# A change to a kernel

A Trainium2 kernel in raw Bass. Each change is traced through the code before it is run; then its result is given, and at the end why.

## The inputs

The reference program's inputs, by name, type and shape:

~~~text
x: float32 [2, 1024, 256]
ctx_1024: float32 [2, 154, 256]
mask_SxS_bc0: bool [1024, 1024]
L0_xattn_Wq: float32 [256, 256]
L0_xattn_Wk: float32 [256, 256]
L0_xattn_Wv: float32 [256, 256]
L0_xattn_hist_W: float32 [256, 512]
L0_xattn_hist_b: float32 [512]
L0_xattn_hist_ln_g: float32 [512]
L0_xattn_hist_ln_b: float32 [512]
L0_xattn_ctx_W1: float32 [512, 128]
L0_xattn_ctx_b1: float32 [128]
L0_xattn_ctx_W2: float32 [128, 1]
L0_xattn_ctx_b2: float32 [1]
L0_xattn_kg_W1: float32 [512, 256]
L0_xattn_kg_b1: float32 [256]
L0_xattn_kg_ln_g: float32 [256]
L0_xattn_kg_ln_b: float32 [256]
L0_xattn_kg_W2: float32 [256, 144]
L0_xattn_kg_b2: float32 [144]
L0_xattn_proj_W: float32 [256, 256]
L0_xattn_proj_b: float32 [256]
L0_ffn_norm_w: float32 [256]
L0_ffn_w_macro: float32 [4, 256]
L0_ffn_w_micro: float32 [4, 2, 256]
L0_ffn_w1: float32 [8, 512, 256]
L0_ffn_w2: float32 [8, 256, 512]
~~~

## The kernel

This version passes the check below. Parts that the changes do not touch are left out, as marked.

~~~python
from contextlib import ExitStack
import concourse.bass as bass
from concourse import mybir
ALU = mybir.AluOpType
ACT = mybir.ActivationFunctionType
F32 = mybir.dt.float32
F32R = mybir.dt.float32r
BF16 = mybir.dt.bfloat16
X = mybir.AxisListType.X
P = 128
B, T, D = 2, 1024, 256
H, HD = 16, 16
DC = D // P
NT = B * T // P
TB = T // P
LPAD, RPAD = 3, 1
W = LPAD + T + RPAD
# ... lines 18 to 20 left out
UH = 8
NU = 2 * B
GH = 4
NG = NU * UH // GH
QB = 512
NQB = T // QB
VW = HD + 1
KROWS = 3 * HD
MROW = 2 * KROWS
BIG = 1.0e30
E, F, GROUPS = 8, 512, 4
FC = F // P
NB = B * T // QB
# ... lines 34 to 44 left out
class Steps:
    def __init__(self, engine, sem):
        self.engine, self.sem, self.n = engine, sem, 0
    def mark(self, ins):
        ins.then_inc(self.sem, 1)
        self.n += 1
        return self.n
    def link(self, ins):
        self.mark(ins)
        self.engine.wait_ge(self.sem, self.n)
def qblock_items():
    return [(qb, kt) for qb in range(NQB) for kt in range((qb + 1) * QB // P)]
ITEMS = qblock_items()
NI = len(ITEMS)
HALF_SLOTS = 5
# ... lines 60 to 65 stand in the diff
    qs_d = nc.dram_tensor("q_parts_scratch", (2, NU, P, 3, T), F32, kind="Internal").ap()
    ks_d = nc.dram_tensor("k_parts_scratch", (2, NU, P, W), F32, kind="Internal").ap()
    ao_d = nc.dram_tensor("attn_scratch", (B * T, D), F32, kind="Internal").ap()
    qk_d = nc.dram_tensor("general_qk_scratch", (2, NU * P, W), F32, kind="Internal").ap()
    v_d = nc.dram_tensor("general_v_scratch", (B * H, P, TB, HD), F32, kind="Internal").ap()
    oh_d = nc.dram_tensor("general_out_scratch", (B * H, P, TB, HD), F32, kind="Internal").ap()
    x1_d = nc.dram_tensor("residual_scratch", (B * T, D), F32, kind="Internal").ap()
    with ExitStack() as whole:
        def sem(name):
            return whole.enter_context(nc.semaphore(name))
        def keep(name, shape, dt=F32):
            return whole.enter_context(nc.sbuf_tensor(name, shape, dt))
        ident = keep("ident", [P, P])
        vkeep = keep("vkeep", [P, NKEEP])
        ones = keep("ones", [P, 1])
        const_ready = sem("const_ready")
        vkeep_in = sem("vkeep_in")
        with ExitStack() as two:
            def sb2(name, shape, dt=F32):
                return two.enter_context(nc.sbuf_tensor(name, shape, dt))
            qT = sb2("qT", [P, NU, W])
            kT = sb2("kT", [P, NU, W])
            vaug = sb2("vaug", [P, NT * H * VW + 32])
# ... lines 89 to 108 stand in the diff
        x_sb = sb("x_sb", [P, NT, D])
        xnT = sb("xnT", [P, DC, NT * P])
        ctx_sb = sb("ctx_sb", [P, DC, NCT * S2])
        hist_w = sb("hist_w", [P, DC, CW])
# ... lines 113 to 136 left out
        mask_words = sb("mask_words", [P, TB, T // 4], mybir.dt.int32)
        causal = sb("causal", [P, 2 * T], BF16)
        differs = sb("differs", [P, T], BF16)
# ... lines 140 to 142 left out
        dve_steps, pool_steps = sem("dve_steps"), sem("pool_steps")
        x_in = [sem(f"x_in{i}") for i in range(4)]
        hist_in, cw_in, qkv_in, vrow_in = sem("hist_in"), sem("cw_in"), sem("qkv_in"), sem("vrow_in")
        pads_ready = sem("pads_ready")
        mask_in, causal_ready, diff_ready, flag_ready = (sem(n) for n in (
            "mask_in", "causal_ready", "diff_ready", "flag_ready"))
        xvar_ready, xstd_ready, xn_ready = sem("xvar_ready"), sem("xstd_ready"), sem("xn_ready")
# ... lines 150 to 158 stand in the diff
            a, b = VEC[name]
            return vrow[0:rows, a:b]
        @block.sync
        def _(sp):
            sp.dma_start(ctx_sb[:], ctxT.rearrange("(c p) s -> p c s", p=P)).then_inc(hist_in, 16)
            sp.dma_start(hist_w[:], hist_W.rearrange("(c p) n -> p c n", p=P)).then_inc(hist_in, 16)
            for n in range(4):
                src = x[n * 512:(n + 1) * 512, :].rearrange("(t p) d -> p t d", p=P)
                sp.dma_start(x_sb[:, 4 * n:4 * n + 4, :], src).then_inc(x_in[n], 16)
            sp.dma_start(vrow[:], vecs.partition_broadcast(P)).then_inc(vrow_in, 16)
            for w, dram in ((wq, Wq), (wk, Wk), (wv, Wv)):
                sp.dma_start(w[:], dram.rearrange("(c p) n -> p c n", p=P)).then_inc(qkv_in, 16)
# ... lines 171 to 176 stand in the diff
            for u in range(NU):
                b, half = divmod(u, 2)
                row = kern_d[b:b + 1, half * UH * TAPS:(half + 1) * UH * TAPS]
# ... lines 180 to 185 stand in the diff
            pool.wait_ge(pool_steps, 1)
            nc.gpsimd.affine_select(out=ident[:], in_=ident[:], compare_op=ALU.not_equal, fill=1.0, base=0,
                                    pattern=[[-1, P]], channel_multiplier=1).then_inc(const_ready, 1)
            nc.gpsimd.memset(ones[:], 1.0).then_inc(const_ready, 1)
            nc.gpsimd.memset(vaug[:], 1.0).then_inc(pads_ready, 1)
            for t in (qT, kT):
                nc.gpsimd.memset(t[:, :, 0:LPAD], 0.0).then_inc(pads_ready, 1)
                nc.gpsimd.memset(t[:, :, LPAD + T:W], 0.0).then_inc(pads_ready, 1)
            nc.gpsimd.memset(causal[:], 0.0).then_inc(pool_steps, 1)
# ... lines 195 to 200 stand in the diff
            done = [0]
            def take():
                i = done[0]
                done[0] += 1
                bank = banks[i % 4]
                item = ring[i]
                if i >= 4:
                    pe.wait_ge(work_free, i - 3)
                if item[0] == "xT":
                    _, c, n = item
                    pe.wait_ge(xn_ready, 4 * n + 4)
                    for k in range(4):
                        last = nc.tensor.transpose(bank[:, k * P:(k + 1) * P],
                                                   x_sb[:, 4 * n + k, c * P:(c + 1) * P], ident[:])
                elif item[0] == "qk":
                    _, which, u, blk = item
                    b, half = divmod(u, 2)
                    if i == 8:
                        pe.wait_ge(qkv_in, 48)
                        pe.wait_ge(work_free, 8)
                    t0 = b * T + blk * QB
                    for c in range(DC):
                        last = nc.tensor.matmul(bank[:], (wq, wk)[which][:, c, half * P:(half + 1) * P],
# ... lines 224 to 241 left out
            for t in range(NCT):
                for c in range(CW // P):
                    last = nc.tensor.transpose(cbank[t][:, c * S2:(c + 1) * S2], eh[:, t, c * P:(c + 1) * P],
                                               ident[0:S2, 0:S2])
# ... lines 246 to 256 left out
            for t in range(NCT):
                last = nc.tensor.matmul(cbank[1][0:1, t * S2:(t + 1) * S2], awc[:, t:t + 1],
                                        ident[0:S2, 0:S2], start=True, stop=True)
# ... lines 260 to 265 left out
            for t in range(NCT):
                b, part = divmod(t, 2)
# ... lines 268 to 271 left out
            for c in range(CW // P):
                for t in range(NCT):
                    b, part = divmod(t, 2)
# ... lines 275 to 297 left out
        def _(act):
            done = [0]
            def take():
# ... lines 301 to 307 left out
                elif item[0] == "qk":
                    _, which, u, blk = item
                    if i == 8:
                        act.wait_ge(pads_ready, 5)
# ... lines 312 to 316 left out
                ins.then_inc(work_free, 1)
# ... lines 318 to 348 left out
        def _(dve):
# ... lines 350 to 367 left out
            for t in range(NT):
                nc.vector.tensor_scalar(x_sb[:, t, :], x_sb[:, t, :], mv[:, t, 0:1], rstd[:, t:t + 1],
                                        ALU.subtract, ALU.mult).then_inc(xn_ready, 1)
# ... lines 371 to 390 left out
            for t in range(NCT):
                last = nc.vector.tensor_tensor(eh[:, t, :], eh[:, t, :], vec("hist_beta", S2), ALU.add)
                s.mark(last) if t < NCT - 1 else last.then_inc(ctx_dve, 1)
            compare_mask(0, 4)
            dve.wait_ge(ctx_pe, 2)
            for t in range(NCT):
                last = nc.vector.tensor_copy(ehT[:, t, :, :].rearrange("p c s -> p (c s)"), cbank[t][:, 0:CW // P * S2])
                s.mark(last) if t < NCT - 1 else last.then_inc(ctx_dve, 1)
# ... lines 399 to 412 left out
            nc.vector.tensor_tensor(awr[:], scores, aws[:, 0:B].unsqueeze(2).to_broadcast([1, B, 2 * S2]),
                                    ALU.subtract).then_inc(ctx_dve, 1)
            dve.wait_ge(flag_ready, 1)
            nc.vector.tensor_copy(mask_flag[:], cbank[0][0:1, 0:1]).then_inc(flag_ready, 1)
# ... lines 417 to 432 left out
            s.link(nc.vector.tensor_scalar(kg[:], kg[:], ks[:, 0:1], kstats[:, 7:8], ALU.subtract, ALU.mult))
# ... lines 434 to 439 left out
            nc.vector.tensor_tensor(kp[:], kp[:], ks[:, 0:H].unsqueeze(2).to_broadcast([B, H, TAPS]),
                                    ALU.subtract).then_inc(ctx_dve, 1)
# ... lines 442 to 448 left out
def newton(nc, s, r, v):
    with ExitStack() as c:
        t = c.enter_context(nc.sbuf_tensor(f"newton{s.n}", [r.shape[0], r.shape[1]], F32))
        s.link(nc.vector.tensor_tensor(t[:], r, r, ALU.mult))
# ... lines 453 to 474 stand in the diff
        mx = sb("mx", [P, GH, TB + (T - QB) // P])
        nm = sb("nm", [P, GH, TB])
        mrow = sb("mrow", [GH * TB, P])
        e01 = sb("e01", [P, 2, 2, TB, GH])
        esum = sb("esum", [P, 2, TB, GH])
        vprev = sb("vprev", [P, TB, GH, HD])
        own = sb("own", [P, 2, TB, GH, HD])
        Pt = sb("Pt", [P, 2, GH, QB])
        oT = sb("oT", [P, 2, QB])
        rl = sb("rl", [P, 4, GH])
        num = sb("num", [P, 4, GH, HD])
        ao = sb("ao", [P, 2, 4, GH, HD])
        spair = [ctx.enter_context(nc.psum_tensor(f"spair{i}", [P, 2, QB], F32)) for i in range(2)]
# ... lines 488 to 494 stand in the diff
        dprod_ready = sem("dprod_ready")
        qhi_out, qlo_out, k_out = sem("qhi_out"), sem("qlo_out"), sem("k_out")
        kq1_in = [sem(f"kq1_in{i}") for i in range(2 * GH)]
        q2_in = [sem(f"q2_in{i}") for i in range(2)]
# ... lines 499 to 505 left out
        def ucol(t, u, t0, shift):
            return t[:, u, LPAD + t0 + shift:LPAD + t0 + shift + QB]
        def stage_ring(g):
            out = []
            nxt = g + 1
            if nxt < NG:
# ... lines 512 to 515 left out
                for n, c in enumerate(CHUNKS):
# ... lines 517 to 527 left out
        def stage_items(g, slot):
            return [it for s_, it in rings[g] if s_ == slot]
        flat = [it for g in range(-1, NG + 1) for s_ in range(NI + 1) for it in stage_items(g, s_)]
        ring_index = {it: n for n, it in enumerate(flat)}
        block = ctx.enter_context(nc.Block())
        @block.sync
        def _(sp):
            def write_parts(u):
                for half in range(2):
                    n = 2 * u + half
                    t0 = half * QB
                    sp.wait_ge(qhi_ready, n + 1)
# ... lines 540 to 547 stand in the diff
                u, h0 = g // 2, GH * (g % 2)
# ... lines 549 to 563 stand in the diff
                u, h0 = g // 2, GH * (g % 2)
                if g >= 1:
                    sp.wait_ge(s_full, 2 * (NI * (g - 1) + (QB // P if qb == 0 else NI)))
                sp.wait_ge(qlo_out, 32 * (u + 1))
                for h in range(GH):
                    r = HD * (h0 + h)
                    for part in range(2):
                        sp.dma_start(Q2[part * KROWS:(part + 1) * KROWS, qb, h, :].bitcast(F32),
                                     qs_d[1, u, r:r + HD, :, qb * QB:(qb + 1) * QB]).then_inc(q2_in[qb], 16)
            def load_vprev(g):
                b, h0 = g // 4, GH * (g % 4)
                if g >= 1:
                    sp.wait_ge(own_ready, 3 * g)
                for k in range(TB):
                    sp.dma_start(vprev[1:P, k, :, :],
                                 vaug_t[0:P - 1, b * TB + k, h0:h0 + GH, 0:HD]).then_inc(vprev_in, 16)
                    sp.dma_start(vprev[0:1, k, :, :],
                                 vaug_t[P - 1:P, b * TB + max(k - 1, 0), h0:h0 + GH, 0:HD]).then_inc(vprev_in, 16)
            def place_max(g):
                sp.wait_ge(ring_free, ring_index[("turn_m", g)] + 1)
                s0 = GH * (g % 2)
                sp.dma_start(Q1[MROW:MROW + 1, s0:s0 + GH, :].bitcast(F32), mrow[:]).then_inc(mrow_in, 16)
            def write_ao(g, qb):
                n = 2 * g + qb
                sp.wait_ge(ao_ready, n + 1)
                b, h0 = g // 4, GH * (g % 4)
                r0 = b * T + qb * QB
                dst = ao_d[r0:r0 + QB, h0 * HD:(h0 + GH) * HD].rearrange("(k p) d -> p k d", p=P)
# ... lines 592 to 613 left out
                    load_q2(g + 1, 1)
            write_ao(NG - 1, 1)
            for done in ao_out:
                sp.wait_ge(done, 16 * NG)
# ... lines 618 to 645 stand in the diff
                    t0 = half * QB
                    pool.wait_ge(taps_done, 2 * u + half + 1)
                    for kind, terms in enumerate((((qf[:, 0, :], -1), (q1a[:], 0), (q2a[:], 1)),
                                                  ((qf[:, 0, :], -2), (qf[:, 1, :], -1), (q2b[:], 0)))):
                        dp = dprod[:, kind, t0:t0 + QB]
                        s.mark(nc.gpsimd.tensor_tensor(dp, terms[0][0], ucol(kT, u, t0, terms[0][1]), ALU.mult))
                        s.link(nc.gpsimd.tensor_tensor(pa[:], terms[1][0], ucol(kT, u, t0, terms[1][1]), ALU.mult))
                        s.link(nc.gpsimd.tensor_tensor(dp, dp, pa[:], ALU.add))
                        s.link(nc.gpsimd.tensor_tensor(pa[:], terms[2][0], ucol(kT, u, t0, terms[2][1]), ALU.mult))
                        nc.gpsimd.tensor_tensor(dp, dp, pa[:], ALU.add).then_inc(dprod_ready, 1)
                        pool.wait_ge(dprod_ready, 2 * (2 * u + half) + kind + 1)
            def own_terms(g):
                b, h0, w = g // 4, GH * (g % 4), g % 2
# ... lines 659 to 661 left out
                e = [e01[:, w, k, :, :].unsqueeze(3).to_broadcast([P, TB, GH, HD]) for k in range(2)]
                nc.gpsimd.tensor_tensor(esum[:, w], e01[:, w, 0], e01[:, w, 1], ALU.add).then_inc(own_ready, 1)
                s.mark(nc.gpsimd.tensor_tensor(own[:, w], vaug_t[:, b * TB:(b + 1) * TB, h0:h0 + GH, 0:HD], e[0],
# ... lines 665 to 668 left out
                pool.wait_ge(pool_steps, s.n)
# ... lines 670 to 678 left out
        def _(act):
# ... lines 680 to 712 left out
                    if g % 2 == 0 and g // 2 + 1 < NU and i in (HALF_SLOTS - 2, 2 * HALF_SLOTS - 2):
                        round_q(2 * (g // 2 + 1) + i // HALF_SLOTS)
                if g + 1 < NG:
                    own_exps(g + 1)
# ... lines 717 to 723 stand in the diff
                if n >= 2:
                    pe.wait_ge(ring_free, n - 1)
                if it[0] == "diag":
                    u = it[1]
                    pe.wait_ge(dprod_ready, 4 * (u + 1))
                    for kind in range(2):
                        for k in range(TB):
                            col = (kind * TB + k) * UH
                            last = nc.tensor.matmul(bank[:, col:col + UH], dprod[:, kind, k * P:(k + 1) * P],
                                                    sumsel[:], start=True, stop=True)
                elif it[0] == "max":
# ... lines 735 to 741 stand in the diff
                    last = nc.tensor.matmul(bank[:, 0:hi - lo], Q1[0:MROW, slot, qt * P:(qt + 1) * P],
                                            K[0:MROW, slot, lo:hi], start=True, stop=not masked)
                    if masked:
                        o = ma - (qt * P - 2)
                        last = nc.tensor.matmul(bank[:, ma - lo:mb - lo], identb[:], mask_q[:, o:o + mb - ma],
                                                start=False, stop=True)
                elif it[0] == "turn_m":
                    g = it[1]
                    pe.wait_ge(nm_ready, g + 1)
                    last = nc.tensor.transpose(bank[0:GH * TB, 0:P], nm[:].rearrange("p h t -> p (h t)"), ident[:])
                else:
                    _, g, qb = it
                    pe.wait_ge(o_ready, 2 * g + qb + 1)
                    for k in range(4):
                        last = nc.tensor.transpose(bank[:, k * P:(k + 1) * P], oT[:, qb, k * P:(k + 1) * P], ident[:])
                last.then_inc(ring_full, 1)
            def scores(g, i, pair, ring_between):
# ... lines 759 to 769 left out
                for j in range(2):
# ... lines 771 to 773 left out
                    slot = GH * (g % 2) + h
# ... lines 775 to 777 left out
                    nc.tensor.matmul(bank[:, o:QB], K[:, slot, keys], Q1[:, slot, q0:q1], start=True, stop=False)
                    last = nc.tensor.matmul(bank[:, o:QB], K[0:MROW, slot, keys], Q2[:, qb, h, o:QB],
                                            start=False, stop=not masked)
                    if masked:
                        a, b_ = ma - qb * QB, mb - qb * QB
                        last = nc.tensor.matmul(bank[:, a:b_], identb[:], mask_k[:, ma - kt * P:mb - kt * P],
                                                start=False, stop=True)
                last.then_inc(s_full, 1)
            def weigh(g, i):
# ... lines 787 to 793 left out
                for h in range(GH):
                    c0 = (t * H + GH * (g % 4) + h) * VW
                    last = nc.tensor.matmul(pv[qb][32 * h:32 * h + 32, off:QB], vaug[:, c0:c0 + 32],
# ... lines 797 to 820 left out
        def _(dve):
            s = Steps(dve, dve_steps)
            def taps(n, steps):
                u, half = divmod(n, 2)
# ... lines 825 to 832 left out
                for step in steps:
# ... lines 834 to 836 left out
                    else:
                        src = mid[j][0] if i == 1 else mid[j][1]
# ... lines 839 to 841 left out
                        ins = nc.vector.scalar_tensor_tensor(dst, q[i], k[i][j], src, ALU.mult, ALU.add)
# ... lines 843 to 846 left out
            def low_parts(n):
# ... lines 848 to 850 left out
                nc.vector.tensor_tensor(qlo[:], qf[:], qhi[:].bitcast(F32), ALU.subtract).then_inc(qlo_ready, 1)
            def ring_give(it):
# ... lines 853 to 855 left out
                if it[0] == "diag":
                    ins = nc.vector.tensor_copy(d01[:].rearrange("p c t h -> p (c t h)"), bank[:, 0:2 * TB * UH])
                    ins.then_inc(ring_free, 1)
                    dve.wait_ge(ring_free, n + 1)
                    s.mark(nc.vector.tensor_scalar(d01[:, 1, 0, :], d01[:, 1, 0, :], first_neg[:, 0:1], None, ALU.add))
# ... lines 861 to 870 left out
                else:
# ... lines 872 to 880 left out
                    s.mark(nc.vector.tensor_tensor(rl[:], o[:, :, :, HD], esum[:, w, rows, :], ALU.add))
                    ins = nc.vector.tensor_tensor(num[:], o[:, :, :, 0:HD], own[:, w, rows, :, :], ALU.add)
# ... lines 883 to 885 left out
                    nc.vector.tensor_tensor(ao[:, m % 2], num[:], rl[:].unsqueeze(3).to_broadcast([P, 4, GH, HD]),
                                            ALU.mult).then_inc(ao_ready, 1)
            def finish_max(g):
# ... lines 889 to 893 left out
                hi = (T - QB) // P
# ... lines 895 to 900 left out
                nc.vector.tensor_scalar(nm[:].bitcast(F32R), mx[:, :, 0:TB], -1.0, None, ALU.mult).then_inc(nm_ready, 1)
                dve.wait_ge(nm_ready, g + 1)
                if g >= 2:
                    dve.wait_ge(own_ready, 3 * (g - 1))
# ... lines 905 to 911 stand in the diff
            for it in stage_items(-1, 0):
                ring_give(it)
            finish_max(0)
            for it in stage_items(-1, NI):
                ring_give(it)
            for g in range(NG):
                more = g % 2 == 0 and g // 2 + 1 < NU
                n0 = 2 * (g // 2 + 1)
                for i in range(NI):
                    items = stage_items(g, i)
                    half, third = divmod(i, HALF_SLOTS)
                    if i == NI - 1 and g + 1 < NG:
                        finish_max(g + 1)
                    for m in range(max(len(items), 3)):
                        for it in items[m:m + 1]:
                            ring_give(it)
                        if more and half < 2 and third < 3 and m < 3:
                            taps(n0 + half, [3 * third + m])
                    if more and half < 2 and third == HALF_SLOTS - 1:
                        low_parts(n0 + half)
            for it in stage_items(NG, 0):
                ring_give(it)
def general_attention(nc, sem, ident, qT, kT, vaug_t, mask, kern_d, qk_d, v_d, oh_d, ao_d):
    HEADS = B * H
    NP2 = NQB * TB
    with ExitStack() as ctx:
        def sb(name, shape, dt=F32):
            return ctx.enter_context(nc.sbuf_tensor(name, shape, dt))
        mask_words = sb("g_mask", [P, TB, T // 4], mybir.dt.int32)
        keep = sb("g_keep", [P, TB, T], BF16)
        drop = sb("g_drop", [P, TB, T], BF16)
        shift = sb("g_shift", [P, 3, P])
        corner = sb("g_corner", [P, 2, P])
        qh, kh = sb("g_q", [HD, T]), sb("g_k", [HD, T])
        vh = sb("g_v", [P, TB, HD])
        taps = sb("g_taps", [P, TAPS])
        band = sb("g_band", [P, 3, P])
        part = sb("g_part", [P, 3, P])
        edge = sb("g_edge", [P, 2, 3, P])
        s0 = sb("g_s0", [P, TB, T + 2])
        sc = sb("g_sc", [P, T])
        pr = sb("g_p", [P, T])
        prT = sb("g_pT", [P, TB, P])
        nmax, total = sb("g_nmax", [P, 1]), sb("g_total", [P, 1])
        oh = sb("g_oh", [P, TB, HD])
# ... lines 957 to 969 left out
        def _(sp):
            sp.dma_start(mask_words[:], mask.rearrange("(t p) k -> p t k", p=P)).then_inc(mask_in, 16)
            for n, t in enumerate((qT, kT)):
                sp.dma_start(qk_d[n].rearrange("(u p) t -> p u t", p=P), t[:]).then_inc(dumped, 16)
            for b in range(B):
                for h in range(H):
                    sp.dma_start(v_d[b * H + h], vaug_t[:, b * TB:(b + 1) * TB, h, 0:HD]).then_inc(dumped, 16)
# ... lines 977 to 979 left out
            with sp.Fori(0, HEADS) as i:
                row0 = sp.snap(i * HD)
                sp.wait_ge(o_free, i * TB + 1)
                for n, t in enumerate((qh, kh)):
                    sp.dma_start(t[:], qk_d[n, bass.ds(row0, HD), LPAD:LPAD + T]).then_inc(head_in, 16)
                sp.dma_start(vh[:], v_d[bass.ds(i, 1)].rearrange("o p t d -> (o p) t d")).then_inc(head_in, 16)
# ... lines 986 to 988 left out
                sp.dma_start(oh_d[bass.ds(i, 1)].rearrange("o p t d -> (o p) t d"), oh[:]).then_inc(head_out, 16)
# ... lines 990 to 996 left out
        def _(pool):
# ... lines 998 to 1000 left out
            for i in range(3):
                s.link(nc.gpsimd.affine_select(out=shift[:, i, :], in_=shift[:, i, :], compare_op=ALU.not_equal,
                                               fill=1.0, base=1 - i, pattern=[[-1, P]], channel_multiplier=1))
            for n, base in enumerate((1 - P, P - 1)):
                s.link(nc.gpsimd.affine_select(out=corner[:, n, :], in_=corner[:, n, :], compare_op=ALU.not_equal,
                                               fill=1.0, base=base, pattern=[[-1, P]], channel_multiplier=1))
# ... lines 1007 to 1051 left out
        def _(dve):
# ... lines 1053 to 1058 left out
            nc.vector.tensor_scalar(drop[:], mask_words[:].bitcast(mybir.dt.uint8), -BIG, None, ALU.mult).then_inc(masks_ready, 1)
# ... lines 1060 to 1062 left out
            with dve.Fori(0, HEADS) as i:
# ... lines 1064 to 1067 left out
                nc.vector.tensor_tensor(part[:], wide(shift[:, 1, :]), tap[1], ALU.mult).then_inc(steps, 1)
                dve.wait_ge(steps, i * NS + 2)
                nc.vector.tensor_tensor(band[:], band[:], part[:], ALU.add).then_inc(steps, 1)
                dve.wait_ge(steps, i * NS + 3)
                nc.vector.tensor_tensor(part[:], wide(shift[:, 2, :]), tap[2], ALU.mult).then_inc(steps, 1)
                dve.wait_ge(steps, i * NS + 4)
                nc.vector.tensor_tensor(band[:], band[:], part[:], ALU.add).then_inc(steps, 1)
# ... lines 1075 to 1081 left out
                for qt in range(TB):
# ... lines 1083 to 1096 left out
                    nc.vector.tensor_scalar(oh[:, qt, :], obank[:, 0:HD], spare[:, 0:1], None, ALU.mult).then_inc(o_free, 1)
def block3(nc, sem, ident, vkeep, x, ao_d, x1_d, proj_W, wrT, w1T, w2T, out):
# ... lines 1099 to 1105 left out
    with ExitStack() as ctx:
        def sb(name, shape, dt=F32):
            return ctx.enter_context(nc.sbuf_tensor(name, shape, dt))
# ... lines 1109 to 1119 left out
        both = sb("both", [P, DC, QB])
# ... lines 1121 to 1140 left out
        dve_steps, pool_steps = sem("dve_steps3"), sem("pool_steps3")
# ... lines 1142 to 1145 left out
        consts = sem("consts3")
# ... lines 1147 to 1169 left out
        index = {it: n for n, it in enumerate(order)}
# ... lines 1171 to 1177 left out
        def _(sp):
            for n in range(NB):
                sp.dma_start(z[:, BT * n:BT * n + BT, :],
                             x[n * QB:(n + 1) * QB, :].rearrange("(t p) d -> p t d", p=P)).then_inc(xz_in[n], 16)
                if n == 0:
                    sp.dma_start(rows, ao_d[0:QB, :].rearrange("(t p) d -> p t d", p=P)).then_inc(rows_in, 16)
# ... lines 1184 to 1194 left out
            for r in range(NR):
                sp.wait_ge(misc_free, index[("turn_c", r)] + 1)
                if r + 1 < NB:
                    n = r + 1
                    sp.dma_start(rows, ao_d[n * QB:(n + 1) * QB, :].rearrange("(t p) d -> p t d", p=P)).then_inc(rows_in, 16)
# ... lines 1200 to 1210 left out
        def _(pool):
# ... lines 1212 to 1216 left out
            pool.wait_ge(pool_steps, s.n)
            s.mark(nc.gpsimd.memset(minus_low[0:32, :], 0.0))
            for base in (0, 32):
                s.link(nc.gpsimd.affine_select(out=esel_f[:], in_=esel_f[:], compare_op=ALU.not_equal, fill=1.0,
                                               base=-base, pattern=[[-1, E]], channel_multiplier=1))
            nc.gpsimd.tensor_copy(esel[:], esel_f[:]).then_inc(consts, 1)
            for i, (w, e, c) in enumerate(pieces):
# ... lines 1224 to 1230 left out
                nc.gpsimd.tensor_tensor(to(lo), view(stage[:, i % 2, :]), to(hi).bitcast(F32),
                                        ALU.subtract).then_inc(wlo_done, 1)
# ... lines 1233 to 1236 left out
        def _(pe):
            def take(it):
# ... lines 1239 to 1248 left out
                elif kind == "proj":
                    _, n, half = it
                    pe.wait_ge(misc_free, index[("aoT", n, DC - 1)] + 1)
# ... lines 1252 to 1258 left out
                elif kind == "z":
                    _, r, half = it
# ... lines 1261 to 1271 left out
                elif kind == "logits":
                    r = it[1]
                    pe.wait_ge(misc_free, index[("x", r, DC - 1)] + 1)
# ... lines 1275 to 1279 left out
                elif kind == "turn_l":
                    r = it[1]
                    pe.wait_ge(misc_free, index[("logits", r)] + 1)
# ... lines 1283 to 1291 left out
            def spread(g):
# ... lines 1293 to 1295 left out
                if e == 0:
                    pe.wait_ge(misc_free, index[("turn_c", g // E)] + 1)
                nc.tensor.matmul(cb[:], esel[:, e:e + 1].to_broadcast([CR, P]), cs[:],
                                 start=True, stop=True).then_inc(cb_full, 1)
            def hidden(kk):
# ... lines 1301 to 1306 left out
                if k == 0:
                    pe.wait_ge(misc_free, index[("x", r, DC - 1)] + 1)
# ... lines 1309 to 1328 left out
            pe.wait_ge(consts, 1)
# ... lines 1330 to 1345 left out
        def _(act):
# ... lines 1347 to 1351 left out
            def steps_at(r, k):
# ... lines 1353 to 1356 left out
                if k == 4 and r >= 1:
                    act.wait_ge(l2_done, KS * r)
                    if n < NB:
                        act.wait_ge(misc_full, index[("proj", n, 1)] + 1)
# ... lines 1361 to 1369 left out
                if k == 12:
                    for c in range(DC):
                        act.wait_ge(misc_full, index[("x", n, c)] + 1)
                        nc.scalar.copy(xT[n % 2][0][:, c, :], misc[index[("x", n, c)] % 2][:]).then_inc(xhi_done, 1)
                if k == 18:
                    act.wait_ge(misc_free, index[("turn_l", n)] + 1)
# ... lines 1376 to 1406 left out
        def _(dve):
# ... lines 1408 to 1424 left out
            def give(it):
# ... lines 1426 to 1432 left out
                elif kind == "proj":
                    _, n, half = it
                    if half == 0:
                        dve.wait_ge(xz_in[n], 16)
                    for j in range(2):
                        t = BT * n + 2 * half + j
                        o = eng.tensor_tensor(z[:, t, :], z[:, t, :], bank[:, j * D:(j + 1) * D], ALU.add)
                        s.mark(o) if j == 0 else o.then_inc(misc_free, 1)
                    dve.wait_ge(misc_free, i + 1)
                    for j in range(2):
                        t = BT * n + 2 * half + j
                        o = eng.tensor_tensor(z[:, t, :], z[:, t, :], proj_b, ALU.add)
                        s.mark(o) if half == 0 or j == 0 else o.then_inc(x1_ready, 1)
                elif kind == "z":
                    _, r, half = it
# ... lines 1448 to 1455 left out
                elif kind == "x":
# ... lines 1457 to 1459 left out
                    eng.tensor_tensor(xlo, bank[:], xT[r % 2][0][:, c, :].bitcast(F32), ALU.subtract).then_inc(misc_free, 1)
# ... lines 1461 to 1463 left out
                elif kind == "turn_l":
# ... lines 1465 to 1473 left out
                    eng.tensor_tensor(pairs, pairs, mm[:, :, 1:1 + GROUPS].unsqueeze(3).to_broadcast([P, BT, GROUPS, 2]),
                                      ALU.subtract).then_inc(misc_free, 1)
# ... lines 1476 to 1481 left out
            def combine(r):
# ... lines 1483 to 1508 left out
                if r:
                    dve.wait_ge(misc_full, index[("turn_c", r - 1)] + 1)
# ... lines 1511 to 1514 left out
            def steps_at(r, k):
# ... lines 1516 to 1535 left out
                if k == 8:
                    if r >= 1:
                        dve.wait_ge(misc_full, index[("z", r - 1, 1)] + 1)
                        dve.wait_ge(misc_free, index[("z", r - 1, 1)] + 1)
                    if n < NB:
                        dve.wait_ge(misc_full, index[("proj", n, 1)] + 1)
# ... lines 1542 to 1546 left out
                if k == 10:
                    root_end(1, rms_std, n + 1)
                    for t in range(BT):
                        o = eng.scalar_tensor_tensor(xn[:, t, :], z[:, BT * blk + t, :], sd[:, 1, t:t + 1], norm_w,
                                                     ALU.mult, ALU.mult)
                        s.mark(o) if t < BT - 1 else o.then_inc(xn_ready, 1)
# ... lines 1553 to 1568 left out
            def low(kk):
                dve.wait_ge(hi_done, kk + 1)
                eng.tensor_tensor(hl[:, kk % SB, :], hs[:, kk % HB, :], hh[:, kk % SB, :].bitcast(F32),
                                  ALU.subtract).then_inc(lo_done, 1)
# ... lines 1573 to 1575 left out
            eng.tensor_tensor(wr[:, :, 32:LR], wr_f[:], wr[:, :, 0:NE12].bitcast(F32),
                              ALU.subtract).then_inc(router_ready, 1)
            dve.wait_ge(consts, 1)
# ... lines 1579 to 1589 left out
def load_piece(nc, engine, stage, w1T, w2T, pieces, i, stage_in):
    w, e, c = pieces[i]
    if w == 1:
        src = w1T[c * P:(c + 1) * P, e, :]
        dst = stage[:, i % 2, :]
    else:
        src = w2T[2 * c * P:(2 * c + 2) * P, e, :].rearrange("(a p) d -> p a d", p=P)
        dst = stage[:, i % 2, :].rearrange("p (a d) -> p a d", a=2)
    engine.dma_start(dst, src).then_inc(stage_in[i % 2], 16)
# ... lines 1599 to 1632 left out
~~~

## The check

Each version is built for the chip and then run in the instruction-level simulator with its race detector on. The run must end, and the outputs must be finite and agree with the reference within bounds. A version can fail by a data race, a semaphore race, a deadlock, NaN or inf, wrong values, a read of memory that it has not written, or a refusal by the build. The simulator fills memory that was never written with NaN and refuses most reads of bytes that still belong to an earlier tile.

## Change 1, to the kernel above

~~~diff
--- before.py
+++ after.py
@@ -60,6 +60,12 @@
 CHUNKS = [(h, qt, c) for h in range(GH) for qt in range(TB) for c in range((qt * P) // QB + 1)]
 def chunk_column(qt, c):
     return qt if c == 0 else TB + qt - QB // P
+def load_keys(sp, K, ks_d, u, h, slot, loaded):
+    r = HD * h
+    for part in range(2):
+        base = ks_d[part, u, r:r + HD, LPAD - 1:LPAD - 1 + T]
+        src = bass.AP(base.tensor, base.offset, [[W, HD], [1, 3], [1, T]])
+        sp.dma_start(K[part * KROWS:(part + 1) * KROWS, slot, :].bitcast(F32), src).then_inc(loaded, 16)
 def build(nc, x, ctxT, hist_W, ctx_W1, kg_W1, kg_W2, Wq, Wk, Wv, proj_W, vecs, wrT, w1T, w2T, mask, out,
           debug=None):
     kern_d = nc.dram_tensor("kern_scratch", (B, H * TAPS), F32, kind="Internal").ap()
@@ -89,20 +95,29 @@
             vaug_t = vaug[:, 0:NT * H * VW].rearrange("p (t h e) -> p t h e", t=NT, h=H)
             mask_flag = sb2("mask_flag", [1, 1], mybir.dt.int32)
             kerP = sb2("kerP", [P, NU, TAPS])
+            identb = sb2("identb", [P, P], BF16)
+            mask_q = sb2("mask_q", [P, P + 2], BF16)
+            mask_k = sb2("mask_k", [P, P + 2], BF16)
+            first_neg = sb2("first_neg", [P, 1])
+            sumsel = sb2("sumsel", [P, UH])
+            khi, klo = (sb2(n, [P, W], F32R) for n in ("khi", "klo"))
+            K = sb2("K", [MROW + 1, 2 * GH, T], F32R)
+            consts = (identb, mask_q, mask_k, first_neg, sumsel)
             block1(nc, sem, ident, ones, vkeep, const_ready, vkeep_in, qT, kT, vaug, vaug_t, kerP,
-                   kern_d, x, ctxT, hist_W, ctx_W1, kg_W1, kg_W2, Wq, Wk, Wv, vecs, mask, mask_flag)
+                   consts, khi, klo, K, ks_d, kern_d, x, ctxT, hist_W, ctx_W1, kg_W1, kg_W2, Wq, Wk, Wv, vecs, mask, mask_flag)
             if debug and debug("b1", locals()):
                 return
             other_mask = nc.values_load(mask_flag[0:1, 0:1], min_val=0, max_val=P)
             with nc.If(other_mask > 0):
                 general_attention(nc, sem, ident, qT, kT, vaug_t, mask, kern_d, qk_d, v_d, oh_d, ao_d)
             with nc.Else():
-                block2(nc, sem, ident, qT, kT, vaug, vaug_t, kerP, qs_d, ks_d, ao_d)
+                block2(nc, sem, ident, qT, kT, vaug, vaug_t, kerP, consts, khi, klo, K, qs_d, ks_d, ao_d)
         if debug and debug("b2", locals()):
             return
         block3(nc, sem, ident, vkeep, x, ao_d, x1_d, proj_W, wrT, w1T, w2T, out)
 def block1(nc, sem, ident, ones, vkeep, const_ready, vkeep_in, qT, kT, vaug, vaug_t, kerP,
-           kern_d, x, ctxT, hist_W, ctx_W1, kg_W1, kg_W2, Wq, Wk, Wv, vecs, mask, mask_flag):
+           consts, khi, klo, K, ks_d, kern_d, x, ctxT, hist_W, ctx_W1, kg_W1, kg_W2, Wq, Wk, Wv, vecs, mask, mask_flag):
+    identb, mask_q, mask_k, first_neg, sumsel = consts
     with ExitStack() as ctx:
         def sb(name, shape, dt=F32):
             return ctx.enter_context(nc.sbuf_tensor(name, shape, dt))
@@ -150,9 +165,11 @@
         work_full, work_free = sem("work_full"), sem("work_free")
         ctx_pe, ctx_dve, ctx_act = sem("ctx_pe"), sem("ctx_dve"), sem("ctx_act")
         kern_out, kern_in = sem("kern_out"), sem("kern_in")
+        khilo_ready, k_out, k0_in = sem("khilo_ready1"), sem("k_out1"), sem("k0_in")
         ring = [("xT", c, n) for n in range(4) for c in range(DC)]
         ring += [("qk", which, u, blk) for u in range(NU) for which in range(2) for blk in range(2)]
         ring += [("v", t) for t in range(NT)]
+        before_keys = ring.index(("qk", 1, 0, 1)) + 1
         before = [0, 12, 16, 20, 24, 28, 32, 36]
         block = ctx.enter_context(nc.Block())
         def vec(name, rows):
@@ -171,6 +188,12 @@
             for w, dram in ((ctx_w1, ctx_W1), (kg_w1, kg_W1), (kg_w2, kg_W2)):
                 sp.dma_start(w[:], dram.rearrange("(c p) n -> p c n", p=P)).then_inc(cw_in, 16)
             sp.dma_start(mask_words[:], mask.rearrange("(t p) k -> p t k", p=P)).then_inc(mask_in, 16)
+            sp.wait_ge(khilo_ready, 2)
+            for part, t in enumerate((khi, klo)):
+                sp.dma_start(ks_d[part, 0], t[:].bitcast(F32)).then_inc(k_out, 16)
+            sp.wait_ge(k_out, 32)
+            for h in range(UH):
+                load_keys(sp, K, ks_d, 0, h, h, k0_in)
             sp.wait_ge(ctx_dve, 12)
             sp.dma_start(kern_d, kp[:].rearrange("b h t -> b (h t)")).then_inc(kern_out, 16)
             sp.wait_ge(kern_out, 16)
@@ -180,6 +203,7 @@
                 src = bass.AP(row.tensor, row.offset, [[TAPS, UH], [0, HD], [1, TAPS]])
                 sp.dma_start(kerP[:, u, :], src).then_inc(kern_in, 16)
             sp.wait_ge(kern_in, 16 * NU)
+            sp.wait_ge(k0_in, 16 * 2 * UH)
         @block.gpsimd
         def _(pool):
             nc.gpsimd.memset(ident[:], 0.0).then_inc(pool_steps, 1)
@@ -195,6 +219,30 @@
             pool.wait_ge(pool_steps, 2)
             nc.gpsimd.affine_select(out=causal[:], in_=causal[:], compare_op=ALU.is_ge, fill=1.0, base=T,
                                     pattern=[[-1, 2 * T]], channel_multiplier=1).then_inc(causal_ready, 1)
+            s = Steps(pool, pool_steps)
+            s.n = 2
+            pool.wait_ge(const_ready, 1)
+            nc.gpsimd.tensor_copy(identb[:], ident[:])
+            for m in (mask_q, mask_k, first_neg, sumsel):
+                s.mark(nc.gpsimd.memset(m[:], 1.0 if m is sumsel else 0.0))
+            pool.wait_ge(pool_steps, s.n)
+            nc.gpsimd.affine_select(out=mask_q[:], in_=mask_q[:], compare_op=ALU.is_ge, fill=-BIG, base=0,
+                                    pattern=[[-1, P + 2]], channel_multiplier=1)
+            nc.gpsimd.affine_select(out=mask_k[:], in_=mask_k[:], compare_op=ALU.is_ge, fill=-BIG, base=-2,
+                                    pattern=[[1, P + 2]], channel_multiplier=-1)
+            nc.gpsimd.affine_select(out=first_neg[:], in_=first_neg[:], compare_op=ALU.is_ge, fill=-BIG, base=-1,
+                                    pattern=[[0, 1]], channel_multiplier=1)
+            s.link(nc.gpsimd.affine_select(out=sumsel[:], in_=sumsel[:], compare_op=ALU.is_ge, fill=0.0, base=0,
+                                           pattern=[[-HD, UH]], channel_multiplier=1))
+            nc.gpsimd.affine_select(out=sumsel[:], in_=sumsel[:], compare_op=ALU.is_ge, fill=0.0, base=HD - 1,
+                                    pattern=[[HD, UH]], channel_multiplier=-1)
+            pool.wait_ge(work_free, before_keys)
+            pool.wait_ge(pads_ready, 5)
+            nc.gpsimd.tensor_copy(khi[:], kT[:, 0, :]).then_inc(khilo_ready, 1)
+            pool.wait_ge(khilo_ready, 1)
+            nc.gpsimd.tensor_tensor(klo[:], kT[:, 0, :], khi[:].bitcast(F32), ALU.subtract).then_inc(khilo_ready, 1)
+            for h in range(0, 2 * GH, GH):
+                nc.gpsimd.memset(K[MROW:MROW + 1, h:h + GH, :].bitcast(F32), 1.0)
         @block.tensor
         def _(pe):
             pe.wait_ge(const_ready, 2)
@@ -453,22 +501,16 @@
         s.link(nc.vector.tensor_tensor(t[:], t[:], v, ALU.mult))
         s.link(nc.vector.tensor_scalar(t[:], t[:], -0.5, 1.5, ALU.mult, ALU.add))
         s.link(nc.vector.tensor_tensor(r, r, t[:], ALU.mult))
-def block2(nc, sem, ident, qT, kT, vaug, vaug_t, kerP, qs_d, ks_d, ao_d):
+def block2(nc, sem, ident, qT, kT, vaug, vaug_t, kerP, consts, khi, klo, K, qs_d, ks_d, ao_d):
+    identb, mask_q, mask_k, first_neg, sumsel = consts
     with ExitStack() as ctx:
         def sb(name, shape, dt=F32):
             return ctx.enter_context(nc.sbuf_tensor(name, shape, dt))
-        identb = sb("identb", [P, P], BF16)
-        mask_q = sb("mask_q", [P, P + 2], BF16)
-        mask_k = sb("mask_k", [P, P + 2], BF16)
-        first_neg = sb("first_neg", [P, 1])
-        sumsel = sb("sumsel", [P, UH])
-        K = sb("K", [MROW + 1, 2 * GH, T], F32R)
         Q1 = sb("Q1", [MROW + 1, 2 * GH, T], F32R)
         Q2 = sb("Q2", [MROW, 2, GH, QB], F32R)
         qf = sb("qf", [P, 3, QB])
         q1a, q2a, q2b = (sb(n, [P, QB]) for n in ("q1a", "q2a", "q2b"))
         qhi, qlo = (sb(n, [P, 3, QB], F32R) for n in ("qhi", "qlo"))
-        khi, klo = (sb(n, [P, W], F32R) for n in ("khi", "klo"))
         pa = sb("pa", [P, QB])
         dprod = sb("dprod", [P, 2, T])
         d01 = sb("d01", [P, 2, TB, UH])
@@ -488,7 +530,6 @@
         ringb = [ctx.enter_context(nc.psum_tensor(f"ring{i}", [P, QB], F32)) for i in range(2)]
         pv = [ctx.enter_context(nc.psum_tensor(f"pv{i}", [P, QB], F32)) for i in range(NQB)]
         dve_steps, pool_steps = sem("dve_steps2"), sem("pool_steps2")
-        const2 = sem("const2_ready")
         taps_done = sem("taps_done")
         qhi_ready, qlo_ready = sem("qhi_ready"), sem("qlo_ready")
         khilo_ready = sem("khilo_ready")
@@ -540,8 +581,8 @@
                     sp.dma_start(qs_d[0, u, :, :, t0:t0 + QB], qhi[:].bitcast(F32)).then_inc(qhi_out, 16)
                     sp.wait_ge(qlo_ready, n + 1)
                     sp.dma_start(qs_d[1, u, :, :, t0:t0 + QB], qlo[:].bitcast(F32)).then_inc(qlo_out, 16)
-                    if half == 0:
-                        sp.wait_ge(khilo_ready, 2 * u + 2)
+                    if half == 0 and u:
+                        sp.wait_ge(khilo_ready, 2 * u)
                         sp.dma_start(ks_d[0, u], khi[:].bitcast(F32)).then_inc(k_out, 16)
                         sp.dma_start(ks_d[1, u], klo[:].bitcast(F32)).then_inc(k_out, 16)
             def load_kq1(g):
@@ -549,15 +590,14 @@
                 if g >= 2:
                     sp.wait_ge(pv_done, NI * (g - 1))
                     sp.wait_ge(s_full, 2 * NI * (g - 1))
-                sp.wait_ge(k_out, 32 * (u + 1))
+                if u:
+                    sp.wait_ge(k_out, 32 * u)
                 sp.wait_ge(qhi_out, 32 * (u + 1))
                 for h in range(GH):
                     slot, r = GH * (g % 2) + h, HD * (h0 + h)
+                    if u:
+                        load_keys(sp, K, ks_d, u, h0 + h, slot, kq1_in[slot])
                     for part in range(2):
-                        base = ks_d[part, u, r:r + HD, LPAD - 1:LPAD - 1 + T]
-                        src = bass.AP(base.tensor, base.offset, [[W, HD], [1, 3], [1, T]])
-                        sp.dma_start(K[part * KROWS:(part + 1) * KROWS, slot, :].bitcast(F32),
-                                     src).then_inc(kq1_in[slot], 16)
                         sp.dma_start(Q1[part * KROWS:(part + 1) * KROWS, slot, :].bitcast(F32),
                                      qs_d[0, u, r:r + HD]).then_inc(kq1_in[slot], 16)
             def load_q2(g, qb):
@@ -618,28 +658,14 @@
         @block.gpsimd
         def _(pool):
             s = Steps(pool, pool_steps)
-            nc.gpsimd.tensor_copy(identb[:], ident[:]).then_inc(const2, 1)
-            for m in (mask_q, mask_k, first_neg, sumsel):
-                s.mark(nc.gpsimd.memset(m[:], 1.0 if m is sumsel else 0.0))
-            pool.wait_ge(pool_steps, s.n)
-            for h in range(0, 2 * GH, GH):
-                s.link(nc.gpsimd.memset(K[MROW:MROW + 1, h:h + GH, :].bitcast(F32), 1.0))
-            nc.gpsimd.affine_select(out=mask_q[:], in_=mask_q[:], compare_op=ALU.is_ge, fill=-BIG, base=0,
-                                    pattern=[[-1, P + 2]], channel_multiplier=1).then_inc(const2, 1)
-            nc.gpsimd.affine_select(out=mask_k[:], in_=mask_k[:], compare_op=ALU.is_ge, fill=-BIG, base=-2,
-                                    pattern=[[1, P + 2]], channel_multiplier=-1).then_inc(const2, 1)
-            nc.gpsimd.affine_select(out=first_neg[:], in_=first_neg[:], compare_op=ALU.is_ge, fill=-BIG, base=-1,
-                                    pattern=[[0, 1]], channel_multiplier=1).then_inc(const2, 1)
-            s.link(nc.gpsimd.affine_select(out=sumsel[:], in_=sumsel[:], compare_op=ALU.is_ge, fill=0.0, base=0,
-                                           pattern=[[-HD, UH]], channel_multiplier=1))
-            nc.gpsimd.affine_select(out=sumsel[:], in_=sumsel[:], compare_op=ALU.is_ge, fill=0.0, base=HD - 1,
-                                    pattern=[[HD, UH]], channel_multiplier=-1).then_inc(const2, 1)
             def prepare(u):
                 if u:
-                    pool.wait_ge(k_out, 32 * u)
-                nc.gpsimd.tensor_copy(khi[:], kT[:, u, :]).then_inc(khilo_ready, 1)
-                pool.wait_ge(khilo_ready, 2 * u + 1)
-                nc.gpsimd.tensor_tensor(klo[:], kT[:, u, :], khi[:].bitcast(F32), ALU.subtract).then_inc(khilo_ready, 1)
+                    if u > 1:
+                        pool.wait_ge(k_out, 32 * (u - 1))
+                    nc.gpsimd.tensor_copy(khi[:], kT[:, u, :]).then_inc(khilo_ready, 1)
+                    pool.wait_ge(khilo_ready, 2 * u - 1)
+                    nc.gpsimd.tensor_tensor(klo[:], kT[:, u, :], khi[:].bitcast(F32),
+                                            ALU.subtract).then_inc(khilo_ready, 1)
                 if u:
                     pool.wait_ge(ring_full, ring_index[("diag", u - 1)] + 1)
                 for half in range(2):
@@ -717,7 +743,6 @@
             turn_out(NG - 1, 1)
         @block.tensor
         def _(pe):
-            pe.wait_ge(const2, 5)
             def ring_take(it):
                 n = ring_index[it]
                 bank = ringb[n % 2]
@@ -735,7 +760,7 @@
                     _, g, (h, qt, c) = it
                     slot = GH * (g % 2) + h
                     if (qt, c) == (0, 0):
-                        pe.wait_ge(kq1_in[slot], 64 * (g // 2 + 1))
+                        pe.wait_ge(kq1_in[slot], 64 * (g // 2) + 32)
                     lo, hi = c * QB, min((c + 1) * QB, (qt + 1) * P)
                     ma, mb = max(qt * P - 2, lo), hi
                     masked = mb > ma
@@ -905,7 +930,6 @@
                 for k in range(2):
                     ins = nc.vector.tensor_tensor(e01[:, g % 2, k], dv[k], nm[:].rearrange("p h t -> p t h"), ALU.add)
                     s.mark(ins) if k == 0 else ins.then_inc(dless_ready, 1)
-            dve.wait_ge(const2, 5)
             for half in range(2):
                 taps(half, range(9))
                 low_parts(half)
~~~

### Trace

1. Hunks in order.
- New `load_keys`: two DMAs from `ks_d[part, u]` into `K[part*48:(part+1)*48, slot]`, 16 each on `loaded`.
- `build`: `identb`, `mask_q`, `mask_k`, `first_neg`, `sumsel`, `khi`, `klo`, `K` move to the `two` stack, so they live through block1, `general_attention` and block2.
- block1: semaphores `khilo_ready1`, `k_out1`, `k0_in`; index `before_keys`.
- block1 SP: stores `khi`, `klo` to `ks_d[:, 0]`, loads `K` slots 0 to 7, final wait `k0_in >= 256`.
- block1 Pool: the constants without `const2`, then `khi`, `klo` for u = 0, then the ones row `K[96]`.
- block2: signature changed, allocations and `const2` removed.
- `write_parts`, `load_kq1`: key work skipped for u = 0; `khilo_ready` and `k_out` thresholds drop one unit.
- block2 Pool `prepare`: the same shift.
- PE: `const2` wait removed, `kq1_in` threshold now `64 * (g // 2) + 32`.
- DVE: `const2` wait removed.

2. Do the moved tensors fit beside block1? Bytes per partition that move: `K` 8×1024×4 = 32768; `khi` and `klo` 2×1028×4 = 8224; `identb` 256; masks 520; `first_neg` 4; `sumsel` 32. Sum 41804. Already in `two`: `qT` and `kT` 16448 each, `vaug` (16×16×17+32)×4 = 17536, `kerP` and `mask_flag` small, plus `ident` 512: about 51 KB. Printed block1 tensors: `x_sb` 16384, `xnT` 16384, `mask_words` 8192, `causal` 4096, `differs` 2048: 47104. Printed total about 140 KB. The Trainium skill, page "SBUF — State Buffer", gives about 208 KiB usable, near 212992 bytes. The block1 allocations in lines 113 to 136 and the sizes of `ctx_sb` and `hist_w` are left out, so the total cannot be formed; some 70 KB remain for them.

3. Do they fit beside `general_attention`, which is built under `nc.If` and now coexists with them? With 51 KB and 41804 the sum is about 197 KB before `vkeep` and `g_taps`, whose sizes are not printed. The margin is about 16 KB. Block2 holds the same set of tensors as before.

4. Is `kT[:, 0, :]` complete when Pool reads it? `ring` has 8 "xT" items (0 to 7), then for u = 0: (0,0,0)=8, (0,0,1)=9, (1,0,0)=10, (1,0,1)=11. `before_keys` = 12. ACT does `ins.then_inc(work_free, 1)` per item in ring order, so `pool.wait_ge(work_free, before_keys)` covers both key blocks of u = 0. The pads are five Pool memsets, covered by `pool.wait_ge(pads_ready, 5)`. Later ACT writes go to `kT[:, u]` with u ≥ 1, other bytes. `klo` reads `khi` after `pool.wait_ge(khilo_ready, 1)`.

5. Pool step counts in block1. `pool_steps` reaches 1 at the `ident` memset and 2 at the `causal` memset; `s.n = 2` matches. Four marks give 6 and the wait is for 6; the link on the first `sumsel` select gives 7 and waits for 7 before the second select reads `sumsel`. `tensor_copy(identb, ident)` follows `wait_ge(const_ready, 1)`. Two Pool instructions increment `const_ready`: the `ident` select and the `ones` memset after it. Can the wait be met by the wrong one? The Trainium skill, page "GPSIMD Engine Reference", states that an instruction completes when all eight cores finish it and that each core moves on to the next once its own share is done. Every core thus finishes its select share before its memset share, so value 1 belongs to the select. The copy also reads each partition on the core that wrote it. Whether the detector tracks the two increments in this order is not stated by the Trainium skill; this stays a small risk.

6. SP in block1. `wait_ge(khilo_ready, 2)` precedes the two stores; `wait_ge(k_out, 32)` is their full count and precedes the loads that read `ks_d`. Eight `load_keys` calls × 2 DMAs × 16 = 256 = `16 * 2 * UH`. The DMAs write `K` partitions 0 to 95, the memset writes partition 96: disjoint, and 96 starts a quadrant. Slot mapping: g = 0 has h0 = 0, slots 0 to 3, heads 0 to 3; g = 1 has h0 = 4, slots 4 to 7, heads 4 to 7. Slot equals head, as in `load_keys(sp, K, ks_d, 0, h, h, k0_in)`.

7. Can the new SP wait close a cycle? It stands after every input DMA (`hist_in`, `x_in`, `vrow_in`, `qkv_in`, `cw_in`, `mask_in`). `khilo_ready` needs `work_free >= 12`, which needs x, the weights and `pads_ready`, all issued earlier. What SP issues later (`kern_out`, `kern_in`) was already behind `ctx_dve >= 12`. `causal_ready` is raised before Pool's new waits. The printed Pool code has nothing after the additions, so no waiter is held behind them.

8. What replaces `const2`? Its five increments guarded PE reads of `identb`, masks and `sumsel`, and DVE reads of `first_neg`. Now `identb`, four selects and the two `K[96]` memsets carry no semaphore. Between writer and reader lie the end of block1's `nc.Block()`, `values_load` and the `nc.If`. What the block exit emits is not printed. Block2 Pool's `ucol(kT, ...)` reads and PE's `vaug` reads have no semaphore from block1 either, and `s.mark` tails such as `kerP` rely on the same boundary only after `kern_in`. Correction: `kerP` has its own completion wait; the boundary carries that wait across engines, as it does for `k0_in` and `k_out1`. The printed lines show no overlap of the two blocks.

9. Block2 counts. `khilo_ready` (fresh semaphore): u = 1 raises 1, 2; waits 2u−1 = 1 on Pool, 2u = 2 on SP. u = 3: 5 and 6. `k_out`: 32 after u = 1, 64 after u = 2, 96 after u = 3. `load_kq1` waits 32u, for u = 3 96. `prepare(2)` waits 32 before overwriting `khi`, the stores of u = 1; `prepare(3)` waits 64. `prepare(1)` overwrites `khi` read by block1's stores, finished at `k_out1 >= 32`. Can stores of u+1 fill the count for u? They need `khilo_ready >= 2u+2`, which follows `k_out >= 32u`, so no.

10. `kq1_in[slot]`: for g = 0, 1 only two `Q1` DMAs, 32; wait 64×0+32 = 32. g = 2, 3 add four DMAs: 96 = 64+32. g = 6, 7: 32+3×64 = 224 = 192+32. Each wait is a full count. Reload of `K` for g ≥ 2 stays behind the `pv_done` and `s_full` waits.

11. Weighing. All changed counts agree, slot mapping holds, no cycle appears, and the printed space sums stay under the limit. The remaining risks are space in block1's unprinted tensors, the `const_ready >= 1` wait and the unsignalled constants across the block boundary. The riskiest new access is Pool's read of `kT[:, 0, :]` while ACT fills it, closed by `pool.wait_ge(work_free, before_keys)`. The forecast is a pass.

Verdict before the run: it passes the check (chance of passing: 66 in 100).

### Result

The version failed with a data race.

~~~text
RaceCondition: Serialization hazard (Pool instruction with Q7 core 6 writing SBUF partitions 96-111 then Pool instruction with Q7 core 0 writing SBUF partitions 96-111): the earlier instruction is Pool instruction #27 and engine Pool is only synchronized with Pool instructions through #26 when the current instruction issues; two Q7 cores both reading, or both writing, the same 16 SBUF partitions at the same time can corrupt data and hang the Pool engine (seen on trn2 hardware). Make the Pool engine wait for the earlier instruction's completion before it issues the current one.
Earlier instruction:
I-136 :  PL TensorTensor wait:S[khilo_ready1]>=1 out=[dt.float32r@klo_set:[[1028, 128], [1, 1028]]] in=[dt.float32@kT_set:[[4112, 128], [1, 1028]], dt.float32@khi_set:[[1028, 128], [1, 1028]]] op=AluOpType.subtract  update:S[khilo_ready1]++1
Current instruction:
I-137 :  PL Memset out=[dt.float32@K_set+786432:[[8192, 1], [1, 4096]]] mode=Const constant=1065353216 
~~~

## Trying a fix

The message names Pool instruction #27, I-137's predecessor I-136: the `klo` subtraction over 128 partitions, whose core 6 writes partitions 96-111. The current I-137 is the `memset` of `K[MROW:MROW + 1, ...]`; MROW is 96, and cores are counted from the operand's start, so core 0 writes there. `pool.wait_ge(khilo_ready, 1)` covers #26, the `khi` copy, only. Change 1 put the `memset` behind the subtraction and dropped its `s.link`. A repair can supply Pool's wait for `khilo_ready` at 2 before the first `memset`. Behind the last `memset`, the Pool code printed in block1 has no wait for its completion before block2's full-partition work. Restoring `s.link` supplies one and, Pool being in order, covers the unsignalled constants too. Waiting there keeps the early key preparation in place.

~~~diff
--- before.py
+++ after.py
@@ -242,6 +242,7 @@
             pool.wait_ge(khilo_ready, 1)
             nc.gpsimd.tensor_tensor(klo[:], kT[:, 0, :], khi[:].bitcast(F32), ALU.subtract).then_inc(khilo_ready, 1)
+            pool.wait_ge(khilo_ready, 2)
             for h in range(0, 2 * GH, GH):
-                nc.gpsimd.memset(K[MROW:MROW + 1, h:h + GH, :].bitcast(F32), 1.0)
+                s.link(nc.gpsimd.memset(K[MROW:MROW + 1, h:h + GH, :].bitcast(F32), 1.0))
         @block.tensor
         def _(pe):
~~~

The wait for 2 makes Pool see I-136 complete before I-137 issues. `s.n` is 7 after the `sumsel` link, so the two links raise and await 8 and 9; printed waits on `pool_steps` in block1 need lower counts. No cycle arises, since Pool waits only for its own work, and no space is added. The remaining risk is a second fault behind the first, in block2's shifted counts or at the block boundary. A pass is likely. Chance of passing: 86 in 100.

The patched version passed the check.

The run confirms the repair as a whole; the patched version was not run on a chip. It cures the fault. No run tested the wait and the links separately; the link between the two memsets orders more than needed, since both run on core 0 and write disjoint bytes. The code at the end of block1 is not printed, so whether the link on the last memset is needed before block2's Pool work is open. The first memset no longer overlaps the subtraction. Two wordings need correcting: "covers #26, the `khi` copy, only" should read through #26, and "Pool waits only for its own work" holds for the added waits, not for `pool.wait_ge(work_free, before_keys)`.

## Why change 1 failed

The rule is the message's: two Q7 cores must not both read, or both write, the same 16 partitions at once, even at different bytes. The Trainium skill, page "GPSIMD Engine Reference", states that consecutive Pool instructions are no barrier between cores. Before the change, `pool.wait_ge(pool_steps, s.n)` ahead of the memsets and `s.link` on each kept them apart. Corruption and hangs were seen on trn2, so a chip is likely harmed (not run).

The trace in hindsight. Step 6 met the memset: "the memset writes partition 96: disjoint, and 96 starts a quadrant". It compared it only with SP's DMAs, by partitions, and never with its Pool neighbour. Step 8 noted that "the two `K[96]` memsets carry no semaphore" but asked only about readers in block2. The diff showed the loss: the removed lines had a wait before the memsets and a link on each, and the added lines had no wait between the subtraction and the memsets and no link on either memset. The trace never asked whether two Pool writes to disjoint bytes are safe. Step 5's remark that the copy reads each partition on the core that wrote it holds for operands of all 128 partitions; it does not carry over to a one-partition operand at 96. Step 11 ranked the `kT` read as riskiest, and its list of remaining risks left this hazard out. Step 4's count of five is right, but one of the five memsets fills `vaug` and is not a pad. The counts of steps 9 and 10 and the printed space sums recount correctly. The `const_ready >= 1` wait stands unchanged in the patched version. The `identb` copy and the mask selects still carry no increment of their own, but the link on the first `sumsel` select shows Pool that they are complete. Their readers on PE, and DVE's read of `first_neg`, in block2 lie behind the block boundary, whose code is not printed.

To carry over. When a GpSimd compute instruction is moved or added, count the cores from the start partition of each operand. Where it and another Pool instruction both read, or both write, the same 16 partitions on different cores, the later one must issue after a wait or an explicit drain that shows the earlier one complete, even where the bytes are disjoint. Where the same core serves those partitions in both, this rule asks for no wait. Compare the `s.link` and wait lines of the removed block with those of the added one.
